# A change to a kernel

A Trainium2 kernel in raw Bass. Each change is traced through the code before it is run; then its result is given, and at the end why.

## The inputs

The reference program's inputs, by name, type and shape:

~~~text
L0_attn_hidden_states: float32 [4, 512, 512]
L0_attn_attention_mask: int32 [2, 1024]
L0_attn_ln_g: float32 [512]
L0_attn_ln_b: float32 [512]
L0_attn_Wq: float32 [512, 512]
L0_attn_bq: float32 [512]
L0_attn_Wqa: float32 [512, 512]
L0_attn_bqa: float32 [512]
L0_attn_Wk: float32 [512, 512]
L0_attn_bk: float32 [512]
L0_attn_Wka: float32 [512, 512]
L0_attn_bka: float32 [512]
L0_attn_Wv: float32 [512, 512]
L0_attn_bv: float32 [512]
L0_ffn_gate_w: int32 [2048, 512]
L0_ffn_gate_scale: float32 [2048]
L0_ffn_up_w: int32 [2048, 512]
L0_ffn_up_scale: float32 [2048]
L0_ffn_down_w: int32 [512, 2048]
L0_ffn_down_scale: float32 [512]
L1_attn_Wq: float32 [512, 2048]
L1_attn_Wk: float32 [512, 2048]
L1_attn_Wv: float32 [512, 2048]
L1_attn_Wz: float32 [512, 2048]
L1_attn_Wa: float32 [512, 16]
L1_attn_Wb: float32 [512, 16]
L1_attn_conv_q_w: float32 [2048, 4]
L1_attn_conv_k_w: float32 [2048, 4]
L1_attn_conv_v_w: float32 [2048, 4]
L1_attn_norm_w: float32 [2048]
L1_attn_Wout: float32 [2048, 512]
L1_ffn_Wg: float32 [8, 512, 512]
L1_ffn_Wu: float32 [8, 512, 512]
L1_ffn_Wd: float32 [8, 512, 512]
L1_ffn_Wr: float32 [512, 8]
L1_ffn_temperature: float32 [1]
~~~

## The kernel

This version passes the check below. Parts that the changes do not touch are left out, as marked.

~~~python
import math
from contextlib import ExitStack, contextmanager
import numpy as np
import concourse.bass as bass
from concourse import mybir
F32 = mybir.dt.float32
F32R = mybir.dt.float32r
I32 = mybir.dt.int32
ALU = mybir.AluOpType
ACT = mybir.ActivationFunctionType
AX = mybir.AxisListType
P = 128
BATCH, SEQ, HID = 4, 512, 512
TOK = BATCH * SEQ
KC = HID // P
NTT = TOK // P
TPB = SEQ // P
HEADS, HDIM, LAGS = 16, 128, 4
INNER = 2048
EXPERTS, EXPERT_WIDTH = 8, 512
UNIT = 256
FPU = UNIT // P
LN_EPS = 1e-5
# ... lines 24 to 27 left out
def product(pe, out, left, right, first=True, last=True):
# ... lines 29 to 35 left out
class Sems:
    def __init__(self, nc, prefix):
        self.nc, self.prefix = nc, prefix
# ... lines 39 to 48 left out
class Chain:
    def __init__(self, eng, sem):
        self.eng, self.sem, self.n = eng, sem, 0
# ... lines 52 to 55 left out
def until(eng, sem, value):
    if not isinstance(value, int) or value > 0:
        eng.wait_ge(sem, value)
class Pooled:
    NAMES = ("q", "k", "qa", "v", "ka")
    SUM, FIRST, SECOND, GAINED, TOTAL = range(5)
    def __init__(self, nc, mem, places, banks, norms):
        sem = Sems(nc, "pool")
        self.mem, (self.first, self.norm) = mem, norms
        self.x_tok, self.ident, self.half = mem["x_tok"], mem["ident"], mem["minus_half"][:, 0:TPB]
        by_chunk = lambda what: places[what].rearrange("p (k n) -> p k n", n=SEQ)
        self.w_hi, self.w_lo = ({n: by_chunk(f"w_{n}_{part}") for n in self.NAMES} for part in ("hi", "lo"))
# ... lines 68 to 74 left out
        self.col, self.scaled, self.ones = places["col"], places["scaled"], places["ones"]
        self.banks, self.pair, self.other = banks
# ... lines 77 to 91 left out
        self.s_t, self.s_hf, self.s_hhi, self.s_hlo = sem("t"), sem("hf"), sem("hhi"), sem("hlo")
# ... lines 93 to 100 left out
    def step(self, kind, b, m, n):
        return b * len(self.order[kind]) + self.order[kind][n, m]
# ... lines 103 to 114 left out
    def row(self, b, t):
        return self.x_tok[:, (b * TPB + t) * HID:(b * TPB + t + 1) * HID]
# ... lines 117 to 172 left out
    def feature(self, act, b, k):
        act.wait_ge(self.s_t, b * KC + k + 1)
        bank = (self.pair + self.other)[k] if b == 0 else self.pair[k % 2]
        act.activation(self.hf(k), bank.rearrange("p (t n) -> p t n", n=P), ACT.Identity, bias=self.column(1, k),
                       scale=self.column(0, k)).then_inc(self.s_hf, 1)
# ... lines 178 to 205 left out
    def exponential(self, act, kind, b, m):
# ... lines 207 to 212 left out
        act.activation(self.expw[:, m, :], self.banks[m], ACT.Exp, bias=self.scaled[:, n:n + 1],
                       scale=1.0 / math.sqrt(HID)).then_inc(self.s_ev, 1)
    def inverses(self, act, kind, b, ms):
# ... lines 216 to 222 left out
        for m in ms:
            act.wait_ge(self.s_inv[kind], self.inverted(b, m, 0) + 1)
            act.activation(self.inverse(kind, b, m), self.inverse(kind, b, m), ACT.Exp,
                           scale=-1.0).then_inc(self.s_inv[kind], 1)
# ... lines 227 to 287 left out
    def totals(self, dve, kind, b, ms):
        every = self.ones.to_broadcast([P, SEQ])
        for m in ms:
            c = self.out[kind][:, m, :]
            self.own(dve, kind, b, m, self.GAINED)
            dve.tensor_tensor_scan(c, every, c, 0.0, ALU.mult, ALU.subtract).then_inc(self.s_step[kind], 1)
    def add_back(self, dve, b, t, banks):
        dve.wait_ge(self.s_b, b * TPB + t + 1)
        dve.tensor_tensor(self.row(b, t), self.row(b, t), banks[t], ALU.add).then_inc(self.s_add, 1)
# ... lines 297 to 300 left out
class Turn:
    def __init__(self, nc, name, mem):
        sem = Sems(nc, name)
        self.mem = mem
        self.s_turn, self.s_hi, self.s_lo = sem("turn"), sem("hi"), sem("lo")
        self.banks = {}
    def turn(self, pe, g, banks, s_row=None, free=None, tiles=range(TPB)):
        self.banks[g] = banks
        for t in tiles:
            if s_row is not None:
                pe.wait_ge(s_row, g * TPB + t + 1)
# ... lines 312 to 322 left out
    def high(self, act, g, tiles=range(TPB)):
        for t in tiles:
            act.wait_ge(self.s_turn, g * TPB + t + 1)
            act.activation(self.place("xT_hi", g, t), self.turned(g, t), ACT.Copy).then_inc(self.s_hi, 1)
    def low(self, dve, g, tiles=range(TPB)):
        for t in tiles:
            dve.wait_ge(self.s_hi, g * TPB + t + 1)
            dve.tensor_tensor(self.place("xT_lo", g, t), self.turned(g, t), f32(self.place("xT_hi", g, t)),
                              ALU.subtract).then_inc(self.s_lo, 1)
class Norm:
    def __init__(self, nc, ctx, name, mem):
        sem = Sems(nc, name)
        self.mem = mem
        small = lambda what, shape: ctx.enter_context(nc.sbuf_tensor(f"{name}_{what}", shape, F32))
        self.stats, self.mv = small("stats", [P, TPB, 6]), small("mv", [P, TPB, 2])
        self.std, self.rstd = small("std", [P, TPB]), small("rstd", [P, TPB])
        self.s_stat, self.s_std, self.s_row = sem("stat"), sem("std"), sem("row")
    def of(self, g, n):
        return g * (2 * TPB + 1) + n
    def row(self, g, t):
        return self.mem["x_tok"][:, (g * TPB + t) * HID:(g * TPB + t + 1) * HID]
    def statistics(self, dve, g):
        for t in range(TPB):
            self.statistic(dve, g, t)
        self.aggregate(dve, g)
    def statistic(self, dve, g, t):
        dve.bn_stats(self.stats[:, t, :], self.row(g, t)).then_inc(self.s_stat, 1)
    def aggregate(self, dve, g):
        for t in range(TPB):
            dve.wait_ge(self.s_stat, self.of(g, t + 1))
            dve.bn_aggr(self.mv[:, t, :], self.stats[:, t, :]).then_inc(self.s_stat, 1)
        dve.wait_ge(self.s_stat, self.of(g, 2 * TPB))
        dve.tensor_scalar(self.std[:, :], self.mv[:, :, 1], LN_EPS, None, ALU.add).then_inc(self.s_stat, 1)
    def root(self, pool, g):
        pool.wait_ge(self.s_stat, self.of(g, 2 * TPB + 1))
        pool.tensor_tensor(self.rstd[:, :], self.std[:, :], self.mem["minus_half"][:, 0:TPB],
                           ALU.pow).then_inc(self.s_std, 1)
    def normalise(self, dve, g):
        dve.wait_ge(self.s_std, g + 1)
        for t in range(TPB):
# ... lines 363 to 379 stand in the diff
            dve.bn_aggr(self.mv[:, t, :], self.stats[:, t, :]).then_inc(self.s_stat, 1)
        dve.wait_ge(self.s_stat, self.of(g, 2 * TPB))
        dve.tensor_scalar(self.cols(self.std, g), self.mv[:, :, 1], LN_EPS, None, ALU.add).then_inc(self.s_stat, 1)
        dve.tensor_scalar(self.cols(self.mean, g), self.mv[:, :, 0], -1.0, None, ALU.mult).then_inc(self.s_stat, 1)
    def root(self, pool, g):
        pool.wait_ge(self.s_stat, self.of(g, 2 * TPB + 2))
        pool.tensor_tensor(self.cols(self.rstd, g), self.cols(self.std, g), self.mem["minus_half"][:, 0:TPB],
                           ALU.pow).then_inc(self.s_std, 1)
        pool.wait_ge(self.s_std, 2 * g + 1)
        pool.tensor_tensor(self.cols(self.bias, g), self.cols(self.mean, g), self.cols(self.rstd, g),
                           ALU.mult).then_inc(self.s_std, 1)
# ... lines 391 to 399 stand in the diff
        sem = Sems(nc, name)
        self.x_tok, self.xT_hi, self.xT_lo = mem["x_tok"], mem["xT_hi"], mem["xT_lo"]
        self.quantised, self.expert_weight = scales is not None, expert_weight
        if scales is not None:
            self.scale_gate, self.scale_up, self.scale_down = scales
        self.flat, self.w_hi, self.w_lo = places["raw"], places["w_hi"], places["w_lo"]
        self.gated, self.inner = places["gated"], places["inner"]
        self.in_hi, self.in_lo = places["in_hi"], places["in_lo"]
        self.G, self.U, self.D = banks
        self.s_raw = [sem("raw0"), sem("raw1")]
        self.s_deq, self.s_whi, self.s_wlo = sem("deq"), sem("whi"), sem("wlo")
        self.s_g, self.s_u, self.s_silu, self.s_h = sem("g"), sem("u"), sem("silu"), sem("h")
        self.s_hhi, self.s_hlo, self.s_d, self.s_acc = sem("hhi"), sem("hlo"), sem("d"), sem("acc")
# ... lines 413 to 416 left out
    def dequantise(self, dve, u):
        flat = self.flat[u % 2]
        dve.wait_ge(self.s_raw[u % 2], (u // 2 + 1) * 48)
        for m in range(2):
            dve.tensor_scalar(flat[m], flat[m].bitcast(I32), 128.0, None, ALU.subtract).then_inc(self.s_deq, 1)
# ... lines 422 to 426 left out
    def split_hi(self, act, u, mats=range(3)):
        for m in mats:
# ... lines 429 to 432 left out
            act.activation(self.w_hi[u % 2][m], self.flat[u % 2][m], ACT.Copy).then_inc(self.s_whi, 1)
    def split_lo(self, pool, u, mats=range(3)):
        for m in mats:
            pool.wait_ge(self.s_whi, u * 3 + m + 1)
            pool.tensor_tensor(self.w_lo[u % 2][m], self.flat[u % 2][m], f32(self.w_hi[u % 2][m]),
                               ALU.subtract).then_inc(self.s_wlo, 1)
    def gate_up(self, pe, u, t, halves=range(FPU)):
        p = u % 2
        if t == 0:
            pe.wait_ge(self.s_wlo, u * 3 + 2)
        for f in halves:
            r = u * self.CH + t * FPU + f
            until(pe, self.s_h, r - 1)
            for m, (out, done) in enumerate(((self.G, self.s_g), (self.U, self.s_u))):
                left = [(self.w_hi[p][m][:, k * UNIT + f * P:k * UNIT + (f + 1) * P],
                         self.w_lo[p][m][:, k * UNIT + f * P:k * UNIT + (f + 1) * P]) for k in range(KC)]
                right = [(self.xT_hi[t][:, k, :], self.xT_lo[t][:, k, :]) for k in range(KC)]
                product(pe, out[f], left, right).then_inc(done, 1)
    def down(self, pe, u, t, free=None, banks=None):
        p, s = u % 2, u * BATCH + t
        if t == 0:
            pe.wait_ge(self.s_wlo, u * 3 + 3)
        pe.wait_ge(self.s_hlo, (s + 1) * FPU)
        for tt in range(TPB):
            until(pe, self.s_acc, s * TPB + tt - (TPB - 1))
            if free is not None:
                free(tt)
            at = slice(tt * P, (tt + 1) * P)
            left = [(self.in_hi[t % 2][:, f, at], self.in_lo[t % 2][:, f, at]) for f in range(FPU)]
# ... lines 462 to 467 stand in the diff
        until(act, self.s_h, r - 1)
        if self.quantised:
            ins = act.activation(self.gated[f], self.G[f], ACT.Silu,
                                 scale=self.scale_gate[:, u * FPU + f:u * FPU + f + 1])
        else:
            ins = act.activation(self.gated[f], self.G[f], ACT.Silu)
        ins.then_inc(self.s_silu, 1)
    def inner_hi(self, act, u, t, f):
        act.wait_ge(self.s_h, u * self.CH + t * FPU + f + 1)
        until(act, self.s_d, (u * BATCH + t - 1) * TPB)
        act.activation(self.in_hi[t % 2][:, f, :], self.inner[f], ACT.Copy).then_inc(self.s_hhi, 1)
    def inner_lo(self, pool, u, t, f):
        pool.wait_ge(self.s_hhi, u * self.CH + t * FPU + f + 1)
        pool.tensor_tensor(self.in_lo[t % 2][:, f, :], self.inner[f], f32(self.in_hi[t % 2][:, f, :]),
                           ALU.subtract).then_inc(self.s_hlo, 1)
    def chunk(self, dve, u, t, f):
        r = u * self.CH + t * FPU + f
        dve.wait_ge(self.s_silu, r + 1)
        dve.wait_ge(self.s_u, r + 1)
        until(dve, self.s_hlo, r - 1)
        if self.quantised:
            ins = dve.scalar_tensor_tensor(self.inner[f], self.U[f], self.scale_up[:, u * FPU + f:u * FPU + f + 1],
                                           self.gated[f], op0=ALU.mult, op1=ALU.mult)
# ... lines 491 to 498 stand in the diff
            until(dve, self.s_acc, s - (TPB - 1))
            j = t * TPB + tt
            row = self.x_tok[:, j * HID:(j + 1) * HID]
            if self.expert_weight is None:
                ins = dve.tensor_tensor(row, out, row, ALU.add)
            else:
                e = j * EXPERTS + u * UNIT // EXPERT_WIDTH
                ins = dve.scalar_tensor_tensor(row, out, self.expert_weight[:, e:e + 1], row,
                                               op0=ALU.mult, op1=ALU.add)
            ins.then_inc(self.s_acc, 1)
    def added(self, eng, u, t):
        eng.wait_ge(self.s_acc, (u * BATCH + t + 1) * TPB)
class Projection:
    def __init__(self, nc, name, mem, w, n, by_token, n_tok, w_f, parts, rows, banks, scale=None, by_feature=None):
        sem = Sems(nc, name)
        self.mem, self.w, self.n, self.n_tok, self.scale = mem, w, n, n_tok, scale
        self.by_token, self.by_feature = by_token, by_feature
        self.w_f, (self.w_hi, self.w_lo), self.rows = w_f, parts, rows
        self.prod, self.turned = banks
        self.s_w, self.s_hi, self.s_lo = sem("w"), sem("hi"), sem("lo")
        self.s_p, self.s_r, self.s_t, self.s_c = sem("p"), sem("r"), sem("t"), sem("c")
        if by_feature is not None:
            self.s_out = sem("out")
    def load(self, sp):
        sp.dma_start(self.w_f, self.w).then_inc(self.s_w, 16)
    def split_hi(self, act):
        act.wait_ge(self.s_w, 16)
        act.activation(self.w_hi, self.w_f, ACT.Copy).then_inc(self.s_hi, 1)
    def split_lo(self, pool):
        pool.wait_ge(self.s_hi, 1)
        pool.tensor_tensor(self.w_lo, self.w_f, f32(self.w_hi), ALU.subtract).then_inc(self.s_lo, 1)
# ... lines 530 to 537 left out
    def row(self, act, b):
        act.wait_ge(self.s_p, b + 1)
        if b:
            act.wait_ge(self.s_t, b)
            if self.by_feature is not None:
                act.wait_ge(self.s_out, 16 * b)
        act.activation(self.rows, self.prod, ACT.Copy).then_inc(self.s_r, 1)
    def store(self, sp, b):
# ... lines 546 to 556 left out
    def take(self, dve, first, last):
# ... lines 558 to 561 left out
        else:
            dve.tensor_scalar(self.by_token[:, cols], self.turned[:, cols], self.scale, None,
                              ALU.mult).then_inc(self.s_c, 1)
class Route:
    CENTER, LOWER, UPPER = 1.0 / math.e, 0.5 - math.log(4.0 / 3.0), 0.5
    def __init__(self, nc, ctx, logits, temperature, number):
        sem = Sems(nc, "route")
        def small(what, shape):
            return ctx.enter_context(nc.sbuf_tensor(f"route_{what}", shape, F32))[:, :]
        self.num, self.temp, self.inv_t = small("num", [P, EXPERTS]), small("temp", [P, 1]), small("inv_t", [P, 1])
        self.s_in, self.s_own, self.s_t = sem("in"), sem("own"), sem("t")
        self.s_inh, self.s_dist, self.s_exp = sem("inh"), sem("dist"), sem("exp")
        self.out = logits.rearrange("p (j e) -> p j e", e=EXPERTS)
        self.temperature, self.number = temperature, number
    def place(self, views):
        tiles = [t.rearrange("p (j e) -> p j e", e=EXPERTS) for t in views[:9]]
        self.inh, self.dist, self.zone, self.wz, self.fb, self.key, self.picked, self.both, self.left = tiles
# ... lines 579 to 584 left out
        act.activation(self.inh, self.out, ACT.Sigmoid, scale=self.inv_t).then_inc(self.s_inh, 1)
# ... lines 586 to 588 left out
        act.activation(self.wz, self.dist, ACT.Exp, scale=-1.0 / 0.1).then_inc(self.s_exp, 1)
        act.activation(self.fb, self.dist, ACT.Exp, scale=-1.0 / 0.3).then_inc(self.s_exp, 1)
# ... lines 591 to 593 left out
    def vector(self, dve):
        inh, dist, zone, wz, fb, out = self.inh, self.dist, self.zone, self.wz, self.fb, self.out
        key, picked, both, left = self.key, self.picked, self.both, self.left
# ... lines 597 to 599 left out
        step = Chain(dve, self.s_own).link
# ... lines 601 to 603 left out
        step(dve.scalar_tensor_tensor(zone, inh, UPPER, zone, op0=ALU.is_le, op1=ALU.mult))
# ... lines 605 to 635 left out
class Step:
    def __init__(self, s):
        self.s, self.head, self.b = s, s // BATCH, s % BATCH
        self.wbuf, self.ybuf, self.rbuf = self.head % 2, s % 2, s % 4
def layers(nc, mem, a, lag_b, saved, store):
    x_tok, ident = mem["x_tok"], mem["ident"]
# ... lines 642 to 648 left out
    EUNITS = EXPERTS * EXPERT_WIDTH // UNIT
# ... lines 650 to 652 left out
    with phase(nc) as ctx:
        small = lambda what, n: ctx.enter_context(nc.sbuf_tensor(what, [P, n], F32))[:, :]
# ... lines 655 to 664 left out
        MAT = KC * HID
        small("spacing_of_rows", 336)
        early = overlay("pool", [(f"{what}_{part}", MAT, F32R) for what in ("w_qa", "w_v", "w_ka", "m")
                                 for part in ("hi", "lo")])
        for g in range(BATCH):
            for what in ("xT_hi", "xT_lo"):
                rows = ctx.enter_context(nc.sbuf_tensor(f"{what}{g}", [P, KC, SEQ], F32R))
                mem.setdefault(what, []).append(rows[:, :, :])
        xT_hi, xT_lo = mem["xT_hi"], mem["xT_lo"]
        scale_down = overlay("dense", [("scale_down", HID, F32)])["scale_down"]
# ... lines 675 to 684 stand in the diff
                          + [(what, MAT, F32) for what in ("xn", "kf", "mixed", "vf", "res", "qf")]
                          + [(what, MAT, F32R) for what in ("h_hi", "h_lo")]
                          + [("expw", MAT, F32), ("col", 7 * KC, F32), ("scaled", 2 * KC, F32), ("ones", 1, F32)]})
            norm_x = ScalarNorm(nc, room, "norm_x", mem)
        ffn = overlay("ffn", [(f"{what}{p}{m}", WIDTH, dt) for p in range(2)
                              for what, dt in (("raw", F32), ("w_hi", F32R), ("w_lo", F32R)) for m in range(3)]
                      + [(f"{what}{f}", SEQ, F32) for what in ("gated", "inner") for f in range(FPU)]
                      + [(f"{what}{r}", FPU * SEQ, F32R) for what in ("in_hi", "in_lo") for r in range(2)])
# ... lines 693 to 732 left out
        D = [T, O, OP0, OP1]
# ... lines 734 to 739 left out
        experts = Gated(nc, "experts", mem, places, gated_banks, expert_weight=expert_weight)
        factors = Projection(nc, "factors", mem, a["head_factors"], 2 * HEADS, lag_a, HEADS, w_f, factor_parts,
                             factor_rows, OP, scale=0.5, by_feature=lag_b)
# ... lines 743 to 751 left out
        s_silu, s_sz = sem("silu"), sem("sz")
# ... lines 753 to 763 left out
        s_y, s_yhi, s_ylo = sem("y"), sem("yhi"), sem("ylo")
        s_op, s_acc = sem("op"), sem("acc")
        s_mean, s_root = sem("mean"), sem("root")
        s_res, s_with = [sem("res0"), sem("res1")], sem("with")
        s_store = sem("store")
        def slots():
            for s in range(STEPS):
# ... lines 771 to 776 stand in the diff
            def _(sp):
                rows_of = lambda t, g: t[:, g * TPB * HID:(g + 1) * TPB * HID]
                def load_head(head):
                    for n in range(4):
                        sp.dma_start(raw[n], a["head_weights"][head, :, n * HW:(n + 1) * HW]).then_inc(s_raw, 16)
                    sp.dma_start(raw_out, a["head_out"][head, :, :]).then_inc(s_raw, 16)
                def factor_row(st):
                    row = st.head + HEADS
                    sp.dma_start(b_row[:, 0:SEQ], lag_b[row:row + 1, st.b * SEQ:(st.b + 1) * SEQ]
                                 .to_broadcast([P, SEQ])).then_inc(s_b, 16)
                def save(g):
                    sp.wait_ge(norm1.s_row, g * TPB + TPB)
                    if g > 1:
                        sp.wait_ge(s_save, g * 16)
                    sp.dma_start(rows_of(saved, g), rows_of(x_tok, g)).then_inc(s_save, 16)
                def load_residual(g):
                    for t in range(TPB):
                        j = g * TPB + t
                        sp.dma_start(residual[g % 2][t], saved[:, j * HID:(j + 1) * HID]).then_inc(s_res[g % 2], 16)
                pool_w = {n: a["w_" + n] for n in Pooled.NAMES}
                for t in range(TPB):
                    sp.dma_start(pooled.row(0, t), a["x"][0, t * P:(t + 1) * P, :]).then_inc(pooled.s_first[t], 16)
                pooled.load_weight(sp, pool_w, "q")
                sp.dma_start(ident[:, :], a["identity"]).then_inc(pooled.s_small, 16)
                sp.dma_start(pooled.col, a["columns"]).then_inc(pooled.s_small, 16)
# ... lines 802 to 866 left out
                sp.wait_ge(s_with, 2 * TPB)
                load_residual(3)
                sp.wait_ge(s_with, BATCH * TPB)
                sp.wait_ge(router.s_t, BATCH)
                sp.wait_ge(s_move2, STEPS * 32)
                experts.load(sp, 1, expert_w)
# ... lines 873 to 883 stand in the diff
                    left = [(head_hi[st.wbuf][n][:, k * HDIM:(k + 1) * HDIM], head_lo[st.wbuf][n][:, k * HDIM:(k + 1) * HDIM])
                            for k in range(KC)]
                    product(pe, out, left, [(xT_hi[st.b][:, k, :], xT_lo[st.b][:, k, :]) for k in range(KC)]).then_inc(done, 1)
                def out_projection(st, tiles):
                    if st.b == 0:
                        pe.wait_ge(s_wlo, st.head * 5 + 5)
                    pe.wait_ge(s_ylo, st.s + 1)
                    for t in tiles:
                        until(pe, s_acc, st.s * TPB + t - 1)
# ... lines 893 to 938 left out
                def early_turn(k):
# ... lines 940 to 942 left out
                    elif k == 2:
                        turn0.turn(pe, 0, [A, B, A, B], norm0.s_row, lambda t: pe.wait_ge(turn0.s_lo, t - 1), (2, 3))
# ... lines 945 to 948 left out
                turn0.turn(pe, 1, D, norm0.s_row, lambda t: pe.wait_ge(pooled.s_add, (BATCH - 2) * TPB + t + 1))
# ... lines 950 to 1057 left out
                pe.wait_ge(experts.s_h, FPU)
# ... lines 1059 to 1062 left out
                pe.wait_ge(s_acc, STEPS * TPB)
                router.product_row(pe, 0)
                pe.wait_ge(experts.s_h, 2 * FPU)
# ... lines 1066 to 1069 left out
                experts.gate_up(pe, 0, 2)
                router.turn_row(pe, 1)
                router.product_row(pe, 2)
                pe.wait_ge(experts.s_h, 3 * FPU)
                turn2.turn(pe, 3, [A, S0, S1, B], norm_2.s_row)
                router.turn_row(pe, 2)
                pe.wait_ge(turn2.s_lo, BATCH * TPB)
                router.product_row(pe, 3)
                router.turn_row(pe, 3)
                pe.wait_ge(s_osq, STEPS)
                experts.down(pe, 0, 0, free=lambda tt: pe.wait_ge(*(None, None, (router.s_r, BATCH), (router.s_c, 1))[tt])
# ... lines 1081 to 1094 stand in the diff
                    act.wait_ge(s_raw, head * 80 + 80)
                    for n in mats:
                        if n < 4:
                            act.activation(head_hi[buf][n], raw[n], ACT.Copy).then_inc(s_whi, 1)
                        else:
                            act.activation(wo_hi[buf], raw_out, ACT.Copy).then_inc(s_whi, 1)
                def weight(st, n, j):
                    return at(conv_t, st.head * (3 * LAGS) + n * LAGS + j)
                def step(layer, u, t):
                    for f in range(FPU):
                        layer.silu(act, u, t, f)
                        layer.inner_hi(act, u, t, f)
                def gates(st):
# ... lines 1108 to 1111 left out
                    for t in range(TPB):
                        tok = st.b * TPB + t
                        last = act.activation(gate[:, t, :], b_row[:, t * P:t * P + BAND], ACT.Tanh,
                                              scale=at(lag_a, st.head + tok * HEADS))
                    last.then_inc(s_gate, 1)
                def normed_values(st):
# ... lines 1118 to 1120 left out
                    for t in range(TPB):
                        last = act.activation(values[:, t * HDIM:(t + 1) * HDIM], T[:, t * P:(t + 1) * P], ACT.Copy,
                                              scale=at(rnorm[st.rbuf], 2 * t + 1))
# ... lines 1124 to 1132 left out
                def sum_squares(st):
                    act.wait_ge(s_ot, st.s + 1)
                    for t in range(TPB):
                        tok = st.b * TPB + t
                        last = act.activation(T[:, t * P:(t + 1) * P], T[:, t * P:(t + 1) * P], ACT.Square,
                                              scale=at(rnorm[st.rbuf], 2 * t), accum_out=at(ssum, st.head + tok * HEADS))
# ... lines 1139 to 1147 left out
                for n, c in ((0, 3), (1, 5)):
                    act.activation(pooled.scaled[:, n * KC:(n + 1) * KC], pooled.col[:, c * KC:(c + 1) * KC], ACT.Copy,
                                   scale=1.0 / math.sqrt(HID))
# ... lines 1151 to 1244 left out
                for f, l1, l2, l3 in slots():
# ... lines 1246 to 1268 left out
                    act.activation(c1, A, ACT.Copy, scale=weight(f, 0, TAPS)).then_inc(s_tap, 1)
# ... lines 1270 to 1276 left out
                    act.activation(c2, B, ACT.Copy, scale=weight(f, 1, TAPS)).then_inc(s_tap, 1)
# ... lines 1278 to 1291 left out
                    act.activation(cv, A, ACT.Copy, scale=weight(f, 2, TAPS)).then_inc(s_tap, 1)
# ... lines 1293 to 1317 left out
                for f in range(FPU):
                    experts.silu(act, 0, 2, f)
                router.row(act, 2)
                turn2.high(act, 3)
                router.row(act, 3)
                act.wait_ge(router.s_c, 1)
                route.scalar(act)
                for f in range(FPU):
                    experts.inner_hi(act, 0, 2, f)
                experts.silu(act, 0, 3, 0)
                act.wait_ge(s_op, STEPS * TPB)
                act.wait_ge(s_with, BATCH * TPB)
                experts.split_hi(act, 1, (0, 1))
                experts.silu(act, 0, 3, 1)
# ... lines 1332 to 1343 stand in the diff
                def split_head(head, buf, mats):
                    for n in mats:
                        pool.wait_ge(s_whi, head * 5 + (n + 1))
                        if n < 4:
                            pool.tensor_tensor(head_lo[buf][n], raw[n], f32(head_hi[buf][n]),
                                               ALU.subtract).then_inc(s_wlo, 1)
                        else:
                            pool.tensor_tensor(wo_lo[buf], raw_out, f32(wo_hi[buf]), ALU.subtract).then_inc(s_wlo, 1)
                def step(layer, u, t):
                    for f in range(FPU):
                        layer.inner_lo(pool, u, t, f)
                def mean_root(n, first, last):
                    pool.wait_ge(s_mean, 2 * n)
                    cols = slice(first * TPB, (last + 1) * TPB)
                    pool.tensor_tensor(ms[:, cols], ms[:, cols], half[:, cols], ALU.pow).then_inc(s_root, 1)
# ... lines 1359 to 1428 left out
                for f, l1, l2, l3 in slots():
# ... lines 1430 to 1435 left out
                    pool.tensor_tensor(r1, c1, cos, ALU.mult).then_inc(s_cos, 1)
                    pool.wait_ge(s_c2, f.s * TAPS + TAPS)
                    until(pool, s_move2, f.s * 32)
                    pool.tensor_tensor(r2, c2, cos, ALU.mult).then_inc(s_cos, 1)
# ... lines 1440 to 1442 left out
                    pool.tensor_tensor(squares[0], squares[0], squares[1], ALU.add).then_inc(s_pair, 1)
                    pool.wait_ge(s_n2, f.s + 1)
                    pool.tensor_tensor(rnorm[f.rbuf], norm2, half[:, 0:2 * TPB], ALU.pow).then_inc(s_rn, 1)
                mean_root(1, 0, 2)
                norm_2.root(pool, 0)
                norm_2.root(pool, 1)
                mean_root(2, 3, 3)
                router.split_lo(pool)
                experts.inner_lo(pool, 0, 0, 0)
                norm_2.root(pool, 2)
                experts.inner_lo(pool, 0, 0, 1)
                norm_2.root(pool, 3)
                step(experts, 0, 1)
# ... lines 1456 to 1469 stand in the diff
                    for f in range(FPU):
                        layer.chunk(dve, u, t, f)
                def normed(norm, g):
                    norm.statistics(dve, g)
                    norm.normalise(dve, g)
                def tap(n, st, src, out, shift, done):
                    until(dve, done, st.s * TAPS + shift - 1)
                    wj = at(conv_t, st.head * (3 * LAGS) + n * LAGS + TAPS - shift)
                    dve.scalar_tensor_tensor(out[:, shift:], src[:, 0:SEQ - shift], wj, out[:, shift:],
                                             op0=ALU.mult, op1=ALU.add).then_inc(done, 1)
                def accumulate(st, t):
                    row = x_tok[:, (st.b * TPB + t) * HID:(st.b * TPB + t + 1) * HID]
                    dve.wait_ge(s_op, st.s * TPB + t + 1)
                    if st.head == 0:
                        dve.wait_ge(s_save, max(st.b + 1, 2) * 16)
                        dve.tensor_scalar(row, OP[t % 2], at(rnorm[st.rbuf], 2 * t), None, ALU.mult).then_inc(s_acc, 1)
                    else:
                        until(dve, s_acc, st.s * TPB + t - 1)
                        dve.scalar_tensor_tensor(row, OP[t % 2], at(rnorm[st.rbuf], 2 * t), row,
                                                 op0=ALU.mult, op1=ALU.add).then_inc(s_acc, 1)
                def gains(st):
                    dve.wait_ge(s_gate, st.s + 1)
                    dve.scalar_tensor_tensor(gate[:, :, :], gate[:, :, :], 1.0,
                                             band_t.unsqueeze(1).to_broadcast([P, TPB, BAND]),
                                             op0=ALU.add, op1=ALU.mult).then_inc(s_gain, 1)
                def probabilities(st):
# ... lines 1496 to 1498 left out
                    dve.tensor_tensor(prob[:, :, :], gate[:, :, :], scores[:, :, 0:BAND], ALU.mult).then_inc(s_prob, 1)
                def gated_output(st):
                    dve.wait_ge(s_sz, st.s + 1)
                    dve.wait_ge(s_mix, st.s + 1)
                    dve.scalar_tensor_tensor(O, O, at(norm_t, st.head), zs, op0=ALU.mult, op1=ALU.mult).then_inc(s_y, 1)
                def y_low(st):
                    dve.wait_ge(s_yhi, st.s + 1)
                    until(dve, s_op, (st.s - 1) * TPB)
                    dve.tensor_tensor(y_lo[st.ybuf], O, f32(y_hi[st.ybuf]), ALU.subtract).then_inc(s_ylo, 1)
                def mean_squares(n, first, last):
# ... lines 1509 to 1511 left out
                    dve.tensor_reduce(ms[:, cols], of_heads, AX.X, ALU.add).then_inc(s_mean, 1)
                    dve.wait_ge(s_mean, 2 * n - 1)
                    dve.tensor_scalar(ms[:, cols], ms[:, cols], 1.0 / (HEADS * HDIM), RMS_EPS,
                                      ALU.mult, ALU.add).then_inc(s_mean, 1)
                def with_residual(g):
                    dve.wait_ge(s_res[g % 2], (g // 2 + 1) * 16 * TPB)
                    dve.wait_ge(s_root, 2 if g == BATCH - 1 else 1)
                    dve.wait_ge(s_acc, ((HEADS - 1) * BATCH + g + 1) * TPB)
                    for t in range(TPB):
                        row = norm_2.row(g, t)
                        dve.scalar_tensor_tensor(row, row, at(ms, g * TPB + t), residual[g % 2][t],
                                                 op0=ALU.mult, op1=ALU.add).then_inc(s_with, 1)
# ... lines 1524 to 1622 left out
                for f, l1, l2, l3 in slots():
# ... lines 1624 to 1658 left out
                    dve.tensor_tensor(cross1, c2, sin, ALU.mult).then_inc(s_cross, 1)
# ... lines 1660 to 1663 left out
                    dve.tensor_tensor(r1, r1, cross1, ALU.subtract).then_inc(s_r1, 1)
                    dve.wait_ge(s_cos, f.s * 2 + 2)
                    dve.wait_ge(s_cross, f.s * 2 + 1)
                    dve.tensor_tensor(r2, r2, cross2, ALU.add).then_inc(s_r2, 1)
# ... lines 1668 to 1673 left out
                    dve.tensor_reduce(norm2, S1.rearrange("p (a n) -> p a n", n=HDIM // 2), AX.X,
                                      ALU.add).then_inc(s_sum, 1)
# ... lines 1676 to 1710 left out
                experts.chunk(dve, 0, 1, 0)
                norm_2.normalise(dve, 3)
                experts.chunk(dve, 0, 1, 1)
                turn2.low(dve, 2)
                chunks_of(experts, 0, 2)
                turn2.low(dve, 3)
                router.take(dve, 0, 3)
                dve.wait_ge(router.s_c, 1)
                route.vector(dve)
# ... lines 1720 to 1738 stand in the diff
    with ExitStack() as ctx:
        mem = {}
        for name, shape in (("x_tok", [P, NTT * HID]), ("ident", [P, P]), ("minus_half", [P, NTT])):
            mem[name] = ctx.enter_context(nc.sbuf_tensor(name, shape, F32))
        layers(nc, mem, a, lag_b, saved, out)
def kernel(**inputs):
    import concourse.bacc as bacc
# ... lines 1746 to 1807 left out
~~~

## The check

Each version is built for the chip and then run in the instruction-level simulator with its race detector on. The run must end, and the outputs must be finite and agree with the reference within bounds. A version can fail by a data race, a semaphore race, a deadlock, NaN or inf, wrong values, a read of memory that it has not written, or a refusal by the build. The simulator fills memory that was never written with NaN and refuses most reads of bytes that still belong to an earlier tile.

## Change 1, to the kernel above

~~~diff
--- before.py
+++ after.py
@@ -363,17 +363,19 @@
             dve.tensor_scalar(self.row(g, t), self.row(g, t), self.mv[:, t, 0:1], self.rstd[:, t:t + 1],
                               ALU.subtract, ALU.mult).then_inc(self.s_row, 1)
 class ScalarNorm(Norm):
-    def __init__(self, nc, ctx, name, mem):
+    def __init__(self, nc, ctx, name, mem, batches=BATCH):
         sem = Sems(nc, name)
-        self.mem = mem
+        self.mem, self.batches = mem, batches
         small = lambda what, shape: ctx.enter_context(nc.sbuf_tensor(f"{name}_{what}", shape, F32))
         self.stats, self.mv = small("stats", [P, TPB, 6]), small("mv", [P, TPB, 2])
-        self.std, self.mean, self.rstd, self.bias = (small(n, [P, NTT])[:, :] for n in ("std", "mean", "rstd", "bias"))
+        self.std, self.mean, self.rstd, self.bias = (small(n, [P, batches * TPB])[:, :] for n in ("std", "mean", "rstd", "bias"))
         self.s_stat, self.s_std, self.s_row = sem("stat"), sem("std"), sem("row")
     def of(self, g, n):
         return g * (2 * TPB + 2) + n
     def cols(self, t, g):
-        return t[:, g * TPB:(g + 1) * TPB]
+        return t[:, self.col(g, 0):self.col(g, TPB)]
+    def col(self, g, t):
+        return g % self.batches * TPB + t
     def aggregate(self, dve, g):
         for t in range(TPB):
             dve.wait_ge(self.s_stat, self.of(g, t + 1))
@@ -391,9 +393,36 @@
     def normalise(self, act, g, out=None, done=None):
         act.wait_ge(self.s_std, 2 * g + 2)
         for t in range(TPB):
-            j = g * TPB + t
+            j = self.col(g, t)
             act.activation(self.row(g, t) if out is None else out[:, t, :], self.row(g, t), ACT.Identity,
                            bias=self.bias[:, j:j + 1], scale=self.rstd[:, j:j + 1]).then_inc(done or self.s_row, 1)
+    def tile_statistics(self, dve, g, t):
+        j, n = self.col(g, t), self.of(g, 4 * t)
+        self.statistic(dve, g, t)
+        dve.wait_ge(self.s_stat, n + 1)
+        dve.bn_aggr(self.mv[:, t, :], self.stats[:, t, :]).then_inc(self.s_stat, 1)
+        dve.wait_ge(self.s_stat, n + 2)
+        dve.tensor_scalar(self.std[:, j:j + 1], self.mv[:, t, 1:2], LN_EPS, None, ALU.add).then_inc(self.s_stat, 1)
+        dve.tensor_scalar(self.mean[:, j:j + 1], self.mv[:, t, 0:1], -1.0, None, ALU.mult).then_inc(self.s_stat, 1)
+    def tile_root(self, pool, g, t, bias=True):
+        j = self.col(g, t)
+        pool.wait_ge(self.s_stat, self.of(g, 4 * t + 4))
+        pool.tensor_tensor(self.rstd[:, j:j + 1], self.std[:, j:j + 1], self.mem["minus_half"][:, 0:1],
+                           ALU.pow).then_inc(self.s_std, 1)
+        if bias:
+            pool.wait_ge(self.s_std, 2 * g + 2 * t + 1)
+            pool.tensor_tensor(self.bias[:, j:j + 1], self.mean[:, j:j + 1], self.rstd[:, j:j + 1],
+                               ALU.mult).then_inc(self.s_std, 1)
+    def tile_normalise(self, act, g, t):
+        j = self.col(g, t)
+        act.wait_ge(self.s_std, 2 * g + 2 * t + 2)
+        act.activation(self.row(g, t), self.row(g, t), ACT.Identity, bias=self.bias[:, j:j + 1],
+                       scale=self.rstd[:, j:j + 1]).then_inc(self.s_row, 1)
+    def tile_close(self, dve, g, t):
+        j = self.col(g, t)
+        dve.wait_ge(self.s_std, 2 * g + 2 * t + 1)
+        dve.tensor_scalar(self.row(g, t), self.row(g, t), self.mv[:, t, 0:1], self.rstd[:, j:j + 1],
+                          ALU.subtract, ALU.mult).then_inc(self.s_row, 1)
 class Gated:
     CH, ROWS = FPU * BATCH, BATCH * TPB
     def __init__(self, nc, name, mem, places, banks, scales=None, expert_weight=None):
@@ -462,6 +491,33 @@
             right = [(self.w_hi[p][2][:, f * HID:(f + 1) * HID], self.w_lo[p][2][:, f * HID:(f + 1) * HID])
                      for f in range(FPU)]
             product(pe, (banks or self.D)[tt], left, right).then_inc(self.s_d, 1)
+    def close(self, pe, u, t):
+        p, s = u % 2, u * BATCH + t
+        w_hi, w_lo = ([w[p][2][:, f * HID:(f + 1) * HID] for f in range(FPU)] for w in (self.w_hi, self.w_lo))
+        def low(tt, f):
+            return pe.matmul(self.D[tt], self.in_lo[t % 2][:, f, tt * P:(tt + 1) * P], w_hi[f], start=False,
+                             stop=f == FPU - 1)
+        def high(tt, f):
+            left = self.in_hi[t % 2][:, f, tt * P:(tt + 1) * P]
+            pe.matmul(self.D[tt], left, w_hi[f], start=f == 0, stop=False)
+            pe.matmul(self.D[tt], left, w_lo[f], start=False, stop=False)
+        pe.wait_ge(self.s_hlo, (s + 1) * FPU - 1)
+        for tt in range(2):
+            until(pe, self.s_acc, s * TPB + tt - (TPB - 1))
+            high(tt, 0)
+            low(tt, 0)
+        pe.wait_ge(self.s_hhi, (s + 1) * FPU)
+        for tt in range(2):
+            high(tt, 1)
+        pe.wait_ge(self.s_hlo, (s + 1) * FPU)
+        for tt in range(2):
+            low(tt, 1).then_inc(self.s_d, 1)
+        for tt in range(2, TPB):
+            until(pe, self.s_acc, s * TPB + tt - (TPB - 1))
+            for f in range(FPU):
+                high(tt, f)
+                last = low(tt, f)
+            last.then_inc(self.s_d, 1)
     def silu(self, act, u, t, f):
         r = u * self.CH + t * FPU + f
         act.wait_ge(self.s_g, r + 1)
@@ -491,8 +547,8 @@
         else:
             ins = dve.tensor_tensor(self.inner[f], self.U[f], self.gated[f], ALU.mult)
         ins.then_inc(self.s_h, 1)
-    def add(self, dve, u, t, banks=None):
-        for tt in range(TPB):
+    def add(self, dve, u, t, banks=None, tiles=range(TPB)):
+        for tt in tiles:
             out = (banks or self.D)[tt]
             s = (u * BATCH + t) * TPB + tt
             dve.wait_ge(self.s_d, s + 1)
@@ -675,10 +731,11 @@
         lag_a, ssum, expert_weight = small("lag_a", NTT * HEADS), small("ssum", NTT * HEADS), small("expert_weight", NTT * EXPERTS)
         ms = small("ms", NTT)
         scale_gate, scale_up = small("scale_gate", UNITS * FPU), small("scale_up", UNITS * FPU)
-        norm1, norm_2, norm3 = (Norm(nc, ctx, f"norm{n}", mem) for n in (1, 2, 3))
+        norm1, norm_2 = (Norm(nc, ctx, f"norm{n}", mem) for n in (1, 2))
+        norm3 = ScalarNorm(nc, ctx, "norm3", mem, 2)
         norm0 = ScalarNorm(nc, ctx, "norm0", mem)
         route = Route(nc, ctx, expert_weight, a["temperature"], a["numbers"])
-        small("spacing", 168 - TPB * (6 + 2) - 4 * NTT)
+        small("spacing", 152 - TPB * (6 + 2) - 4 * NTT)
         with ExitStack() as room:
             early.update({what: room.enter_context(nc.sbuf_tensor(f"pool_{what}", [P, words], dt))[:, :] for what, words, dt in
                           [(f"w_{n}_{part}", MAT, F32R) for n in ("q", "k") for part in ("hi", "lo")]
@@ -771,6 +828,7 @@
                 yield [Step(s - back) if s >= back else None for back in range(4)]
         def at(t, col):
             return t[:, col:col + 1]
+        last_unit, last_batch = EUNITS - 1, BATCH - 1
         last_step, before_last, third = Step(END), Step(END - 1), Step(END - 2)
         with nc.Block() as block:
             @block.sync
@@ -873,11 +931,15 @@
                 for u in range(2, EUNITS):
                     sp.wait_ge(experts.s_wlo, (u - 1) * 3)
                     experts.load(sp, u, expert_w)
-                for g in range(BATCH):
+                for g in range(BATCH - 1):
                     sp.wait_ge(norm3.s_row, g * TPB + TPB)
                     sp.dma_start(store.rearrange("(j p) n -> p j n", p=P)[:, g * TPB:(g + 1) * TPB, :],
                                  rows_of(x_tok, g).rearrange("p (j n) -> p j n", n=HID)).then_inc(s_store, 16)
-                sp.wait_ge(s_store, 16 * BATCH)
+                for t in range(TPB):
+                    j = (BATCH - 1) * TPB + t
+                    sp.wait_ge(norm3.s_row, j + 1)
+                    sp.dma_start(store[j * P:(j + 1) * P, :], x_tok[:, j * HID:(j + 1) * HID]).then_inc(s_store, 16)
+                sp.wait_ge(s_store, 16 * (BATCH - 1 + TPB))
             @block.tensor
             def _(pe):
                 def projection(st, n, out, done):
@@ -1081,14 +1143,21 @@
                              if tt > 1 else None)
                 experts.gate_up(pe, 0, 3)
                 experts.down(pe, 0, 1)
-                for u in range(EUNITS):
+                for u in range(last_unit):
                     for t in range(2 if u == 0 else 0, BATCH):
                         if t + 1 < BATCH:
                             if u or t > 2:
                                 experts.gate_up(pe, u, t + 1)
-                        elif u + 1 < EUNITS:
+                        else:
                             experts.gate_up(pe, u + 1, 0)
                         experts.down(pe, u, t)
+                for t in range(last_batch):
+                    experts.gate_up(pe, last_unit, t + 1, (0,))
+                    if t < last_batch - 1:
+                        experts.gate_up(pe, last_unit, t + 1, (1,))
+                    experts.down(pe, last_unit, t)
+                experts.gate_up(pe, last_unit, last_batch, (1,))
+                experts.close(pe, last_unit, last_batch)
             @block.scalar
             def _(act):
                 def split_head(head, buf, mats):
@@ -1332,12 +1401,23 @@
                 experts.split_hi(act, 1, (2,))
                 for f in range(FPU):
                     experts.inner_hi(act, 0, 3, f)
-                for u in range(1, EUNITS):
+                for u in range(1, last_unit):
                     for t in range(BATCH):
                         step(experts, u, t)
-                        if t == 1 and u + 1 < EUNITS:
+                        if t == 1:
                             act.wait_ge(experts.s_d, u * BATCH * TPB)
                             experts.split_hi(act, u + 1)
+                step(experts, last_unit, 0)
+                step(experts, last_unit, 1)
+                for t in (2, 3):
+                    experts.silu(act, last_unit, t, 0)
+                    experts.inner_hi(act, last_unit, t, 0)
+                    norm3.normalise(act, t - 2)
+                    experts.silu(act, last_unit, t, 1)
+                    experts.inner_hi(act, last_unit, t, 1)
+                norm3.normalise(act, last_batch - 1)
+                for t in range(TPB - 1):
+                    norm3.tile_normalise(act, last_batch, t)
             @block.gpsimd
             def _(pool):
                 half = mem["minus_half"]
@@ -1456,14 +1536,21 @@
                 step(experts, 0, 2)
                 experts.split_lo(pool, 1)
                 step(experts, 0, 3)
-                for u in range(1, EUNITS):
+                for u in range(1, last_unit):
                     for t in range(BATCH):
                         step(experts, u, t)
-                        if t == 1 and u + 1 < EUNITS:
+                        if t == 1:
                             experts.split_lo(pool, u + 1)
-                        if u == EUNITS - 1 and t:
-                            norm3.root(pool, t - 1)
-                norm3.root(pool, BATCH - 1)
+                step(experts, last_unit, 0)
+                step(experts, last_unit, 1)
+                norm3.root(pool, 0)
+                step(experts, last_unit, 2)
+                norm3.root(pool, 1)
+                experts.inner_lo(pool, last_unit, last_batch, 0)
+                norm3.root(pool, 2)
+                experts.inner_lo(pool, last_unit, last_batch, 1)
+                for t in range(TPB):
+                    norm3.tile_root(pool, last_batch, t, t < TPB - 1)
             @block.vector
             def _(dve):
                 def chunks_of(layer, u, t):
@@ -1720,19 +1807,27 @@
                 experts.add(dve, 0, 0)
                 chunks_of(experts, 0, 3)
                 experts.add(dve, 0, 1)
-                for u in range(EUNITS):
+                for u in range(last_unit):
                     for t in range(2 if u == 0 else 0, BATCH):
                         if t + 1 < BATCH:
                             if u or t > 2:
                                 chunks_of(experts, u, t + 1)
-                        elif u + 1 < EUNITS:
+                        else:
                             chunks_of(experts, u + 1, 0)
-                        if u == EUNITS - 1 and t:
-                            experts.added(dve, u, t - 1)
-                            normed(norm3, t - 1)
                         experts.add(dve, u, t)
-                experts.added(dve, EUNITS - 1, BATCH - 1)
-                normed(norm3, BATCH - 1)
+                for t in range(last_batch):
+                    experts.chunk(dve, last_unit, t + 1, 0)
+                    if t < last_batch - 1:
+                        experts.chunk(dve, last_unit, t + 1, 1)
+                    experts.add(dve, last_unit, t)
+                    experts.added(dve, last_unit, t)
+                    norm3.statistics(dve, t)
+                experts.chunk(dve, last_unit, last_batch, 1)
+                for t in range(TPB):
+                    experts.add(dve, last_unit, last_batch, tiles=(t,))
+                    dve.wait_ge(experts.s_acc, (last_unit * BATCH + last_batch) * TPB + t + 1)
+                    norm3.tile_statistics(dve, last_batch, t)
+                norm3.tile_close(dve, last_batch, TPB - 1)
 def program(nc, a, out):
     lag_b = nc.dram_tensor("lag_b_scratch", [2 * HEADS, TOK], F32, kind="Internal").ap()
     saved = nc.dram_tensor("residual_scratch", [P, NTT * HID], F32, kind="Internal").ap()
~~~

### Trace

1. The diff, in order.
 - `ScalarNorm` gains `batches`. std, mean, rstd and bias become `[P, batches*TPB]`, indexed through `col(g, t) = g % batches * TPB + t`.
 - New `tile_statistics`, `tile_root`, `tile_normalise`, `tile_close` work on s_stat, s_std, s_row and one `x_tok` tile.
 - `Gated.close` replaces the last `down`: banks `D`, waits on s_hlo, s_hhi, s_acc, increments of s_d.
 - `add` gains `tiles`.
 - `norm3` becomes a `ScalarNorm` with 2 batches, and the spacing shrinks from 168 to 152.
 - SP stores batch 3 tile by tile, with a final count of 16*(3+4).
 - PE, ACT, Pool and DVE peel off `last_unit`; ACT now normalises norm3, and DVE does only tile 3 of batch 3.

2. Space. The old norm3 had std and rstd of 4 words each, 8 in all. The new one has four of 8 words, 32 in all, so +24 against -16 of spacing. By the requested sizes that is a net 8 words, or 32 bytes, per partition. The spacing is 152 - 32 - 64 = 56 words, still positive. The growth is too small to sum.

3. Loop peeling on PE. EUNITS is 8*512/256 = 16, so last_unit is 15. The loop trip u=14, t=3 issues `gate_up(15, 0)`. The tail issues `gate_up(15,1)`, down 0, `gate_up(15,2)`, down 1, `gate_up(15,3,(0,))`, down 2, `gate_up(15,3,(1,))`, close. Each chunk occurs once. DVE matches: `chunks_of(15, 0)` at u=14, then the chunks of t+1, with chunk (3,1) after statistics of batch 2. Weights: `split_hi` and `split_lo` run at u=14, t=1 for unit 15, and the load covers `range(2, EUNITS)`. Nothing is missing.

4. `close`, u=15, t=3, s=63. The first wait is s_hlo >= 127: half 0 of batch 3 is the 127th increment, and it follows in_hi half 0. Banks D[0] and D[1] take start=True at half 0 once s_acc reaches 249 and 250. s_hhi >= 128 covers in_hi half 1, and s_hlo >= 128 precedes `low(tt, 1)`. Each of four tiles increments s_d once, reaching 256, which `add` awaits as s+1 = 253 to 256. Does an open group lose its written bits? `start` appears once per named bank, and D is four different names, `[T, O, OP0, OP1]`; their allocations are left out. W_lo of matrix 2 was awaited in `down(15, 0)`. This closes.

5. Could ACT deadlock at `norm3.normalise(act, 0)`? It needs s_std >= 2, from `root(0)`, which Pool issues after `step(15, 1)`. That needs s_stat >= 10, from DVE statistics after `add` of batch 0. DVE needs silu of batch 1 before that, which ACT already issued. Later, chunk (2,1) needs silu(2,1), which stands after normalise(0); statistics(0) does not need chunk (2,1). For batch 3: chunk (3,0) follows statistics(1); ACT has issued silu(3,0) before normalise(1); root(1) follows `step(15, 2)`, whose inner_hi(2,1) precedes. `root(2)` waits for statistics(2), which needs down 2 and, ahead of it on DVE, chunk (3,0). No cycle.

6. Reuse of columns: batch 2 takes batch 0's columns. Can DVE write std columns 0..3 while Pool still reads them? Statistics(2) follows s_acc for batch 2, hence s_d of down 2, hence s_hlo of (2,1), which Pool issues after root(0). The same s_hlo follows s_hhi of (2,1), which ACT issues after normalise(0); the Trainium skill's PSUM page calls the ScalarE queue strict FIFO. On Pool, each Q7 core serves its own 16 partitions one instruction after another, and the inner_lo increment waits for all eight cores. So rstd and bias may be overwritten by root(2). Batch 3 against batch 1 goes likewise through (3,1), whose s_hlo `close` awaits before any s_d. Closed by `pe.wait_ge(self.s_hlo, (s + 1) * FPU)`.

7. Counts of the tile functions at g=3. `of(3, n)` is 30+n. Tile 0: statistic 31, aggr 32, std 33, mean 34; `tile_root` awaits 34. Tile 3: 43 to 46, awaited as 46. s_std starts at 6 after three roots. Tile 0 gives 7 then 8, tile 1 gives 9 and 10, tile 2 gives 11 and 12, and tile 3 only 13 since bias is False. `tile_normalise` awaits 8, 10, 12; `tile_close` awaits 13. These are exact, and all s_std increments are Pool's. `mv[:, 3, 0:1]` is written and awaited within tile_statistics. All operands are in SBUF, so Pool is legal.

8. s_row. Who increments it? normalise(0), (1), (2) on ACT give 12. `tile_normalise` for t=0..2 on ACT gives three more. `tile_close` on DVE also ends in `.then_inc(self.s_row, 1)`. SP waits `norm3.s_row, j + 1` with j = 12..15, that is 13, 14, 15, 16. Is the DVE increment forced to be the sixteenth?

9. In `tile_close` DVE has only `dve.wait_ge(self.s_std, 2 * g + 2 * t + 1)`, i.e. 13, raised by Pool's pow for tile 3. Pool's path to it is tile roots 0..2, awaiting s_stat and its own s_std; none waits for s_row or for anything ACT does after inner_hi(3,1). ACT's `tile_normalise(2)` waits 12 and may be pending when s_std reaches 13. Even normalise(2) is unordered with `tile_close`. So the DVE increment may arrive as the 15th, or earlier. With tiles 0 and 1 done by ACT (14), it lifts s_row to 15, and SP passes its wait for 15 and stores tile 2 while ACT still rewrites it in place. The wait for 15 can be met by either engine.

10. Does another line order them? SP's earlier stores wait for at most 12. No `dve.wait_ge(self.s_row, ...)` exists in `tile_close` or in the tail. The final `sp.wait_ge(s_store, 112)` is a matching total of seven stores, but it does not help here. The old code incremented norm3.s_row from DVE alone, so this exposure is new.

11. Weighing. Loop peeling, accumulation, column reuse and s_std/s_stat counts hold. The one fault is s_row raised by ACT and DVE with nothing between them, while SP takes each value as a particular tile. In likely timing the values may even come out right, but the order is not enforced, so a detector that follows semaphores should flag it whatever the timing. The consequent unordered read of tile 2 by the store is the same fault seen as data; the semaphore is met first. The forecast is a semaphore race.

Verdict before the run: it fails with a semaphore race (chance of passing: 9 in 100).

### Result

The version failed with a semaphore race.

~~~text
SemaphoreRace: DVE (I-30748) increments semaphore 108:norm3_row from 15 to 16 and is not ordered after SP (I-897)'s wait for it >= 12, which can be met by Activation (I-22195) (incremented it to 9), Activation (I-22196) (incremented it to 10), Activation (I-22197) (incremented it to 11), Activation (I-22198) (incremented it to 12) and also by Activation (I-22195) (incremented it to 9), Activation (I-22196) (incremented it to 10), Activation (I-22197) (incremented it to 11) and this update: on hardware the wait may pass after either.
~~~

## Trying a fix

Steps 8 and 9 found this: the DVE update of `norm3_row` is `tile_close`, and the wait for 12 is SP's for batch 2, counting Activation's increments to 9 through 12. Tile 3 needs a DVE-only count; `s_stat` supplies one without making DVE wait for Activation.

~~~diff
--- before.py
+++ after.py
@@ -423,5 +423,5 @@
         dve.wait_ge(self.s_std, 2 * g + 2 * t + 1)
         dve.tensor_scalar(self.row(g, t), self.row(g, t), self.mv[:, t, 0:1], self.rstd[:, j:j + 1],
-                          ALU.subtract, ALU.mult).then_inc(self.s_row, 1)
+                          ALU.subtract, ALU.mult).then_inc(self.s_stat, 1)
 class Gated:
     CH, ROWS = FPU * BATCH, BATCH * TPB
@@ -938,5 +938,8 @@
                 for t in range(TPB):
                     j = (BATCH - 1) * TPB + t
-                    sp.wait_ge(norm3.s_row, j + 1)
+                    if t < TPB - 1:
+                        sp.wait_ge(norm3.s_row, j + 1)
+                    else:
+                        sp.wait_ge(norm3.s_stat, norm3.of(last_batch, 4 * TPB + 1))
                     sp.dma_start(store[j * P:(j + 1) * P, :], x_tok[:, j * HID:(j + 1) * HID]).then_inc(s_store, 16)
                 sp.wait_ge(s_store, 16 * (BATCH - 1 + TPB))
~~~

Activation alone now raises `s_row`, to 15, and SP's waits for 13, 14 and 15 name its three tiles. `s_stat` stands at 46 after the tile statistics; `tile_close` makes it 47, after Pool's wait for 46 through `s_std`. SP awaits `of(3, 17)`, also 47. No semaphore or space is added. The remaining risk is a wrong count or a second fault hidden behind the first, in left-out lines; both look small. Chance of passing: 90 in 100.

The patched version passed the check.

The run confirms that the two moved lines close the fault in the simulator; the patched version was not run on a chip. The patch cures it and gives up no overlap: `tile_close` still waits only for `s_std`, and the store of tile 3 waits for DVE's own count. Another place would be `dve.wait_ge(self.s_row, g * TPB + t)` in `tile_close`, in front of DVE's update: a wait for 15, which would make DVE wait for ACT.

## Why change 1 failed

An update that a wait does not count but that could help to meet it must be ordered after that wait, or after the increments that the wait counted. The message reports that DVE's update is not ordered after SP's wait for 12, and the code does not order it after Activation's increments either. Before the change DVE alone raised `norm3.s_row`, in its own program order, so each count could stand only for the tile that SP took it for.

A chip could be harmed: the Trainium skill's architecture overview says engines synchronise only through semaphores, so a late ACT would let unfinished rows be stored. For the wait for 12, ACT would have to lag through batch 3's tiles; for the wait for 15, it is enough that `tile_normalise` of tile 2 is unfinished when `tile_close` ends. This was not run on a chip.

The trace in hindsight. Steps 8 and 9 decided it, and both hold. Step 9 worked its example on the wait for 15; the message names the wait for 12, which the step reached with "Even normalise(2) is unordered with `tile_close`". Its example is a sound consequence too.

Recounted and holding: 127 and 128 on `s_hlo`, 249 and 250 on `s_acc`, 253 to 256 on `s_d`, 34 and 46 on `s_stat`, 13 on `s_std`, and 112 on `s_store`. Step 4 left the banks behind `D` to unprinted lines; the patched version has the same `close` and passes in the simulator. Step 11's data form of the fault, the early store of tile 2, goes with the same repair.

To carry over. When a change moves some increments of a counting semaphore to a second engine, check for every wait on it, earlier ones included, whether the new increment could stand in for a missing one. Look for what orders the new increment after that wait, or after the increments that the wait counts; a correct final total does not show it.
